# A change to a kernel

A Trainium2 kernel in raw Bass. Each change is traced through the code before it is run; then its result is given, and at the end why.

## The inputs

From the reference program:

~~~python
kernel_name = 'mk_recurrent_d1_jaxref_r4_60df3b'
~~~

The reference program's inputs, by name, type and shape:

~~~text
L0_attn_x: float32 [8, 512, 256]
L0_attn_w_q: float32 [256, 256]
L0_attn_w_k: float32 [256, 256]
L0_attn_w_v: float32 [256, 256]
L0_ffn_wqkv: float32 [2, 256, 1536]
L0_ffn_q_scale: float32 [2, 64]
L0_ffn_k_scale: float32 [2, 64]
L0_ffn_wo: float32 [2, 512, 256]
L0_ffn_ln_g: float32 [2, 256]
L0_ffn_ln_b: float32 [2, 256]
L0_ffn_w1: float32 [2, 256, 1364]
L0_ffn_b1: float32 [2, 1364]
L0_ffn_w2: float32 [2, 682, 256]
L0_ffn_b2: float32 [2, 256]
~~~

## The kernel

This version passes the check below. Parts that the changes do not touch are left out, as marked.

~~~python
from contextlib import ExitStack
import numpy as np
import concourse.bass as bass
from concourse import mybir
ALU = mybir.AluOpType
ACT = mybir.ActivationFunctionType
AX = mybir.AxisListType
F32 = mybir.dt.float32
F32R = mybir.dt.float32r
BF16 = mybir.dt.bfloat16
P = 128
B, N, D = 8, 512, 256
TT = N // P
KD = D // P
HEADS, DH = 8, 64
INNER = HEADS * DH
# ... lines 17 to 22 left out
LAYERS = 2
PAIRS = HEADS // 2
UNITS = 2 * PAIRS
QK_SCALE = 8.0
EPS = 1e-5
XW = 2 * (N + 4)
# ... lines 29 to 31 left out
def ge(engine, sem, value):
    if not isinstance(value, int) or value > 0:
        engine.wait_ge(sem, value)
def at(ap, i):
    return ap[:, bass.ds(i, 1)]
def x_view(xT, b):
    return xT[:, bass.ds(b, 1), 0:2 * X1].rearrange("p b (k c) -> p (b k) c", k=KD)[:, :, 0:N]
def h_view(xT, b):
# ... lines 40 to 45 stand in the diff
            return ctx.enter_context(nc.sbuf_tensor("w_" + name, shape, dt))
        self.io = io
        self.wq_hi = sb("wq_hi", [P, KD, 3 * INNER], F32R)
# ... lines 49 to 55 stand in the diff
        self.b1raw = sb("b1raw", [P, LAYERS, W1T])
        self.b1col = sb("b1", [P, LAYERS, W1T])
        self.b2col = sb("b2", [P, LAYERS, KD])
# ... lines 59 to 65 stand in the diff
            sp.dma_start(stage[:, k, :], self.io["wqkv"][layer, k * P:(k + 1) * P]).then_inc(self.S[f"wq_in{k}"], 16)
    def load_w1(self, sp, layer, stage):
        w1 = self.io["w1"][layer].rearrange("(k p) n -> p k n", p=P)
        sp.wait_ge(self.S["w1pad"], layer + 1)
        for s in range(2):
            sp.dma_start(stage[:, :, s * HFULL * P:(s + 1) * HFULL * P], w1[:, :, s * HID:s * HID + HFULL * P]).then_inc(self.S["w1_in"], 16)
# ... lines 72 to 78 stand in the diff
    def load_small(self, sp, scl, scls):
        io, small = self.io, self.S["small"]
        sp.dma_start(self.maskT[:, :], io["fmask"]).then_inc(small, 16)
        sp.wait_ge(self.S["b1pad"], 1)
        for l in range(LAYERS):
            sp.dma_start(self.cosT[:, l], io["fcos"]).then_inc(small, 16)
            sp.dma_start(self.sinT[:, l], io["fsin"]).then_inc(small, 16)
            for j, n in enumerate(("q_scale", "k_scale")):
                row = io[n][l:l + 1, :]
                sp.dma_start(scl[:, l, j, :], row.broadcast_to([P, DH])).then_inc(small, 16)
                for s in range(2):
                    sp.dma_start(scls[:, l, j, s * DH // 2:(s + 1) * DH // 2],
                                 row[:, (1 - s) * DH // 2:(2 - s) * DH // 2].broadcast_to([P, DH // 2])).then_inc(small, 16)
            for dst, n in ((self.gcol, "ln_g"), (self.bcol, "ln_b"), (self.b2col, "b2")):
                sp.dma_start(dst[:, l, :], io[n][l].rearrange("(k p) -> p k", p=P), allow_slow_non_contiguous=True).then_inc(small, 16)
            b1 = io["b1"][l]
            for s in range(2):
                full = b1[s * HID:s * HID + HFULL * P].rearrange("(j p) -> p j", p=P)
                sp.dma_start(self.b1raw[:, l, s * HFULL:(s + 1) * HFULL], full, allow_slow_non_contiguous=True).then_inc(small, 16)
                rest = b1[s * HID + HFULL * P:(s + 1) * HID].rearrange("(p j) -> p j", j=1)
                sp.dma_start(self.b1raw[s * GATE0:s * GATE0 + HREM, l, 2 * HFULL:W1T], rest, allow_slow_non_contiguous=True).then_inc(small, 16)
    SMALL = 16 * (1 + LAYERS * (2 + 2 * 3 + 3 + 4))
    def high_wqkv(self, act, layer, stage, k):
        act.wait_ge(self.S[f"wq_in{k}"], 16 * (layer + 1))
        act.activation(self.wq_hi[:, k, :], stage[:, k, :], ACT.Copy).then_inc(self.S["wq_hi"], 1)
    def high_w1(self, act, layer, stage, k):
        act.wait_ge(self.S["w1_in"], 64 * (layer + 1))
        act.wait_ge(self.S["small"], self.SMALL)
        act.activation(self.w1_hi[:, k, :], stage[:, k, :], ACT.Copy, scale=self.gcol[:, layer, k:k + 1]).then_inc(self.S["w1_hi"], 1)
    def low_wqkv(self, dve, layer, stage, k):
        dve.wait_ge(self.S["wq_hi"], KD * layer + k + 1)
        dve.tensor_tensor(self.wq_lo[:, k, :], stage[:, k, :], self.wq_hi[:, k, :].bitcast(F32), ALU.subtract).then_inc(self.S["wq_lo"], 1)
    def low_w1(self, dve, layer, stage, k):
# ... lines 112 to 117 stand in the diff
        for j in range(W1T):
            for k in range(KD):
                last = pe.matmul(ps[:, j:j + 1], stage[:, k, j * P:(j + 1) * P], self.bcol[:, layer, k:k + 1], start=(k == 0), stop=(k == KD - 1))
        last.then_inc(self.S["b1_ps"], 1)
    def b1_columns(self, dve, layer, ps):
        dve.wait_ge(self.S["b1_ps"], layer + 1)
        dve.tensor_tensor(self.b1col[:, layer, :], ps[:, 0:W1T], self.b1raw[:, layer, :], ALU.add).then_inc(self.S["b1_sb"], 1)
def attention_block(nc, outer, io, W, xT, ident, identb, ones, epsc):
    ctx = ExitStack()
    with ctx:
        def sb(name, shape, dt=F32):
            return ctx.enter_context(nc.sbuf_tensor(name, shape, dt))
        def pb(name):
            return ctx.enter_context(nc.psum_tensor(name, [P, 512], F32))
        def sem(name):
            return outer.enter_context(nc.semaphore("a_" + name))
        QKW = 2 * D
        stage_q = sb("aw_stage", [P, KD, 3 * INNER])
        wraw = stage_q[:, 0, :].rearrange("p (k n) -> p k n", k=3 * KD)
        whi = sb("aw_hi", [P, KD, 3 * D], F32R)
# ... lines 138 to 163 left out
        ring = [pb("a_ring0"), pb("a_ring1")]
# ... lines 165 to 173 left out
        S = {n: sem(n) for n in names}
# ... lines 175 to 188 left out
        WS = W.S
        @block.sync
        def _(sp):
            sp.dma_start(x_in[:, :, :], x_v[0]).then_inc(S["x_in0"], 16)
            for j, w in enumerate(("wq", "wk", "wv")):
                if j == 0:
                    sp.dma_start(ident[:, :], io["ident"]).then_inc(S["id_in"], 16)
                sp.dma_start(wraw[:, KD * j:KD * (j + 1), :], io[w].rearrange("(k p) d -> p k d", p=P)).then_inc(S["w_in"], 16)
            sp.dma_start(cosT[:, :, :], io["acos"]).then_inc(S["c_in"], 16)
            sp.dma_start(sinT[:, :, :], io["asin"]).then_inc(S["c_in"], 16)
            sp.dma_start(maskT[:, :], io["amask"]).then_inc(S["c_in"], 16)
            W.load_small(sp, scl, scls)
            W.load_wo(sp, 0)
            sp.wait_ge(WS["w2pad"], 1)
# ... lines 203 to 205 left out
            def step(i, front, back):
                if has_next(i, front):
                    ge(sp, S["xn"], i + 1)
                    sp.dma_start(at(x_in[:, :, :].unsqueeze(1), 0), x_v[bass.ds(i + 1, 1)].rearrange("b p t d -> p b t d")).then_inc(S["x_in0"], 16)
                if back:
                    ge(sp, S["o_sb"], TT * i)
                    sp.dma_start(s_v[bass.ds(i - 1, 1)].rearrange("b p t d -> p b t d"), O[:, :, :].unsqueeze(1)).then_inc(S["out_dma"], 16)
# ... lines 213 to 215 left out
            sp.wait_ge(S["out_dma"], 16 * (B + 1))
        @block.gpsimd
        def _(pool):
            pool.wait_ge(S["c_in"], 48)
            pool.wait_ge(WS["small"], W.SMALL)
            for l in range(LAYERS):
                for tab, s in ((W.cosT, scl), (W.sinT, scls)):
                    rows = tab[:, l].rearrange("p t j d -> p t (j d)")
                    pool.tensor_tensor(rows, rows, s[:, l].rearrange("p j d -> p (j d)").unsqueeze(1).broadcast_to([P, TT, 2 * DH]), ALU.mult).then_inc(WS["tabs"], 1)
            def step(i, front, back):
                if front:
                    for t in range(TT):
# ... lines 228 to 232 left out
                        pool.tensor_tensor(dst[:, :, :, 0], src[:, :, :, 1], tab[:, :, :, 0], ALU.mult).then_inc(S["t2_done"], 1)
                        pool.tensor_tensor(dst[:, :, :, 1], src[:, :, :, 0], tab[:, :, :, 1], ALU.mult).then_inc(S["t2_done"], 1)
            pipeline(pool, step)
        @block.scalar
        def _(act):
            act.preload_act_table_set(NLE)
            def proj(i, t):
                n = TILES * i + t
                ge(act, S["proj_ps"], n + 1)
                if t < TT:
                    ge(act, S["rot_done"], TT * i + t - 1)
                    act.activation(raw[:, t % 2, :], ring[t % 2][:, :], ACT.Copy).then_inc(S["proj_sb"], 1)
                else:
                    act.activation(V[:, t - TT, :], ring[t % 2][:, 0:D], ACT.Copy).then_inc(S["proj_sb"], 1)
# ... lines 247 to 251 left out
            def high(i):
                ge(act, S["xT_ps"], i + 1)
                for k in (1, 0):
                    act.activation(hhi[:, k, :], ring[k][:, :], ACT.Copy).then_inc(S["xT_hi"], 1)
            def copy_x(i):
                ge(act, S["xT_lo"], KD * i + 1)
                act.activation(xT[:, bass.ds(i, 1), X1:X1 + N], ring[1][:, :].unsqueeze(1), ACT.Copy).then_inc(S["xT_sb"], 1)
# ... lines 259 to 263 left out
            def out(i, t):
# ... lines 265 to 268 left out
                act.activation(O[:, t, :], psO[:, 0:D], ACT.Copy, scale=rinv[:, t:t + 1]).then_inc(S["o_sb"], 1)
            def qk_evac(i, t):
                ge(act, S["qkT_ps"], TT * i + t + 1)
                act.activation(QK[:, :, t * P:(t + 1) * P], qkT_bank[t % 2][:, :].rearrange("p (a c) -> p a c", c=P), ACT.Copy).then_inc(S["qkT_sb"], 1)
            def step(i, front, back):
# ... lines 274 to 291 left out
                if not front:
                    W.high_wqkv(act, 0, stage_q, 1)
# ... lines 294 to 304 left out
                    proj(i, 3)
                if back:
                    out(i, 3)
# ... lines 308 to 313 stand in the diff
                    proj(i, TT)
                    qk_evac(i, 2)
                    proj(i, TT + 1)
# ... lines 317 to 321 left out
            for j in range(3):
                act.wait_ge(S["w_tr"], j + 1)
                act.activation(whi[:, :, j * D:(j + 1) * D], w_bank[j][:, :].rearrange("p (k o) -> p k o", k=KD), ACT.Copy,
# ... lines 325 to 327 left out
        def _(dve):
            dve.memset(epsc[:, :], EPS).then_inc(S["consts"], 1)
            dve.memset(ones[:, :], 1.0 / D)
            dve.memset(xT[:, :, X1 - 1], 0.0)
            dve.memset(W.b1raw[:, :, :], 0.0).then_inc(WS["b1pad"], 1)
            dve.memset(W.w2[:, HFULL, :], 0.0).then_inc(WS["w2pad"], 1)
# ... lines 334 to 350 left out
            def low(i):
                ge(dve, S["xT_ps"], i + 1)
                for k in (1, 0):
                    ge(dve, S["xT_hi"], KD * i + KD - k)
                    dve.tensor_tensor(hlo[:, k, :], ring[k][:, :], hhi[:, k, :].bitcast(F32), ALU.subtract).then_inc(S["xT_lo"], 1)
                dve.tensor_copy(xT[:, bass.ds(i, 1), 0:N], ring[0][:, :].unsqueeze(1)).then_inc(S["xT_sb"], 1)
            def rotate(i, t):
                ge(dve, S["proj_sb"], TILES * i + t + 1)
                r = rot[:, t, :].rearrange("p (q d) -> p q d", q=2)
                tab = cosT[:, t, :].unsqueeze(1).broadcast_to([P, 2, D])
                dve.tensor_tensor(r, raw[:, t % 2, :].rearrange("p (q d) -> p q d", q=2), tab, ALU.mult).then_inc(S["t1_done"], 1)
                ge(dve, S["t1_done"], TT * i + t + 1)
                ge(dve, S["t2_done"], 2 * (TT * i + t + 1))
                dve.tensor_tensor(rot[:, t, :], rot[:, t, :], t2[:, t % 2, :], ALU.add).then_inc(S["rot_done"], 1)
            def maxima(i, t):
                n = TT * (i - 1) + t + 1
                ge(dve, S["s_ps"], n)
                dve.tensor_reduce(nb[:, t:t + 1], psS[t % 2][:, 0:(t + 1) * P], AX.X, ALU.max, negate=True).then_inc(S["m_bias"], 1)
# ... lines 369 to 375 left out
            def step(i, front, back):
# ... lines 377 to 380 left out
                else:
                    dve.wait_ge(S["rot_done"], TT * B)
                    dve.wait_ge(S["xn"], B)
                    dve.wait_ge(S["t2_done"], 2 * TT * B)
                    dve.memset(stage1[:, :, 2 * HFULL * P:], 0.0).then_inc(WS["w1pad"], 1)
# ... lines 386 to 395 left out
                if front:
                    rotate(i, 0)
# ... lines 398 to 404 left out
                if front:
                    rotate(i, 1)
                if back:
                    inverse(i, 3)
                    p_copy(i, 3)
                if not front:
                    for k in range(KD):
# ... lines 412 to 417 stand in the diff
                    rotate(i, 3)
            statistics(0)
            moments(0)
# ... lines 421 to 423 left out
            for j in range(3):
                dve.wait_ge(S["w_hi"], j + 1)
                part = slice(j * D, (j + 1) * D)
                dve.scalar_tensor_tensor(out=wlo[:, :, part], in0=w_bank[j][:, :].rearrange("p (k o) -> p k o", k=KD), scalar=w_scale[j],
                                         in1=whi[:, :, part].bitcast(F32), op0=ALU.mult, op1=ALU.subtract).then_inc(S["w_lo"], 1)
            pipeline(dve, step)
        @block.tensor
        def _(pe):
            pe.wait_ge(S["id_in"], 16)
            pe.wait_ge(S["w_in"], 48)
            for j in range(3):
                for k in range(KD):
                    for o in range(KD):
                        last = pe.transpose(w_bank[j][:, k * D + o * P:k * D + (o + 1) * P],
# ... lines 438 to 484 left out
            def values(i, t):
# ... lines 486 to 491 left out
                last.then_inc(S["o_ps"], 1)
            def step(i, front, back):
# ... lines 494 to 520 left out
                if not front:
                    W.b1_products(pe, 0, stage1, psT)
# ... lines 523 to 532 left out
def layers_block(nc, outer, io, W, xT, ident, identb, ones, epsc):
    ctx, stack = ExitStack(), ExitStack()
    with ctx, stack:
        def sb(name, shape, dt=F32):
            return ctx.enter_context(nc.sbuf_tensor("l_" + name, shape, dt))
        def pb(name, n=1):
            return ctx.enter_context(nc.psum_tensor("l_" + name, [P, 512 * n], F32))
# ... lines 540 to 548 stand in the diff
        probs = part(0, 0).rearrange("p (a c) -> p a c", a=2)
# ... lines 550 to 556 stand in the diff
        ssq = sb("ssq", [P, TT, 2, 2 * HEADS])
        lnq = sb("lnq", [P, TT, 2 * HEADS])
        rn = sb("rn", [P, TT, 2 * HEADS])
# ... lines 560 to 574 stand in the diff
        spare = sb("spare", [P, UNITS])
        sums = sb("sums", [P, 3, TT])
        rinv = sb("rinv", [P, 3, TT])
        ring = [pb("ring0"), pb("ring1")]
        psS = pb("psS", 2)
        psP = pb("psP", 2)
        psF = pb("psF", 2)
        scores_of = (psS, psF)
        down_of = (ring[1][:, :], psS[:, 0:N])
        proj_of = (ring[0][:, :], ring[1][:, :], psP[:, 0:N], psP[:, N:2 * N])
        hidden_of = ((psF[:, 0:N], psF[:, N:2 * N]), (ring[0][:, :], ring[1][:, :]))
# ... lines 586 to 592 stand in the diff
        xs = att[:, :, :].rearrange("p j (b t d) -> p j b t d", b=B, t=TT)
        xs_in = [sem(f"xs_in{b}") for b in range(B)]
        y_of = (psP[:, N:2 * N], psS[:, N:2 * N])
        block = stack.enter_context(nc.Block())
# ... lines 597 to 600 left out
        def pipeline(e, step):
            step(0, 0, None)
            with e.Fori(1, B - 1) as i:
                step(i, 0, 0)
            step(B - 1, 0, 0, True)
            step(B, 1, 0)
            with e.Fori(B + 1, 2 * B) as i:
                step(i, 1, 1)
            step(2 * B, None, 1)
        @block.sync
        def _(sp):
            sp.wait_ge(S["s_ps"], UNITS * B)
            W.load_wqkv(sp, 1, stage)
            sp.wait_ge(S["wo_ps"], B)
            W.load_wo(sp, 1)
            W.load_w1(sp, 1, stage1)
            sp.wait_ge(S["w2_ps"], KD * B)
            W.load_w2(sp, 1)
            sp.wait_ge(S["wo_ps"], LAYERS * B)
            for b in range(B):
                for j, n in enumerate(("x", "s")):
                    sp.dma_start(xs[:, j, b], io[n][b].rearrange("(t p) d -> p t d", p=P)).then_inc(xs_in[b], 16)
# ... lines 623 to 631 left out
            sp.wait_ge(S["out_done"], 16 * (B + 1))
        @block.gpsimd
        def _(pool):
            def add(i, t):
                n = TT * i + t + 1
                ge(pool, S["turned"], 2 * n)
                pool.tensor_tensor(rot[:, t, :], rot[:, t, :], t2[t % 2], ALU.add).then_inc(S["added"], 1)
            def scale(i, t):
# ... lines 640 to 643 left out
                pool.tensor_tensor(r, r, along(rn[:, t, :], DH), ALU.mult).then_inc(S["rot_done"], 1)
            def low(b, n):
                ge(pool, S["h_hi"], n)
                pool.tensor_tensor(hlo[:, :, :], h_view(xT, b), hhi[:, :, :].bitcast(F32), ALU.subtract).then_inc(S["h_lo"], 1)
            def step(i, la, lf, last=False):
                attn, ffn = la is not None, lf is not None
                def low_f():
                    ge(pool, S["f_hi"], i)
                    pool.tensor_tensor(flo[:, :, :], dF, fhi[:, :, :].bitcast(F32), ALU.subtract).then_inc(S["f_lo"], 1)
# ... lines 653 to 658 left out
                if attn:
# ... lines 660 to 665 left out
                    for u in range(UNITS):
                        ge(pool, S["rinv_done"], UNITS * i + u + 1)
                        inv = rinv[:, u % 3, :]
                        if u % 2:
                            pr = Pr[u % 3].rearrange("p (g c) -> p g c", g=4)
                            pool.tensor_tensor(pr, pr, along(inv, 2 * P), ALU.mult).then_inc(S["p_done"], 1)
                        else:
                            pr = Pr[u % 3].rearrange("p (h c) -> p h c", h=2)
                            inv = inv.rearrange("p (h t) -> p h t", h=2)
                            pool.tensor_tensor(pr[:, :, P:2 * P], pr[:, :, P:2 * P], inv[:, :, 0:1].broadcast_to([P, 2, P]), ALU.mult)
                            pool.tensor_tensor(pr[:, :, 2 * P:], pr[:, :, 2 * P:], inv[:, :, 1:2].broadcast_to([P, 2, 2 * P]), ALU.mult).then_inc(S["p_done"], 1)
# ... lines 677 to 679 left out
        def _(act):
            act.preload_act_table_set(NLE)
            def square_of(i, t, c):
                n = TT * i + t
                ge(act, S["proj_ps"], 3 * n + c + 1)
                ge(act, S["ssq_done"], n - 1)
                act.activation(sq[t % 2][:, c * INNER:(c + 1) * INNER], proj_of[(3 * t + c) % 4], ACT.Square).then_inc(S["sq_done"], 1)
            def inverse_norm(i, t):
                n = TT * i + t + 1
                ge(act, S["clamped"], n)
# ... lines 690 to 701 stand in the diff
            def high(b, n):
                ge(act, S["proj_ps"], 3 * TT * (n - 1))
                act.activation(hhi[:, :, :], h_view(xT, b), ACT.Copy).then_inc(S["h_hi"], 1)
            def q_evac(i, t):
                ge(act, S["qT_ps"], TT * i + t + 1)
                act.activation(QT[:, :, t * P:(t + 1) * P], psS[:, 0:512].rearrange("p (a c) -> p a c", c=P), ACT.Copy).then_inc(S["qT_sb"], 1)
            def gelu(i, j, l):
# ... lines 709 to 713 left out
                if j < HFULL:
                    act.activation(G[:, j % 2, :], gate, ACT.Gelu, bias=b1col[:, l, HFULL + j:HFULL + j + 1]).then_inc(S["gelu_done"], 1)
                else:
                    act.activation(G[0:HREM, j % 2, :], gate[GATE0:GATE0 + HREM, :], ACT.Gelu,
                                   bias=b1col[GATE0:GATE0 + HREM, l, 2 * HFULL:W1T]).then_inc(S["gelu_done"], 1)
            def p_evac(i, u):
                ge(act, S["pT_ps"], UNITS * i + u + 1)
                cols = columns_of(u)
                act.activation(PT[:, 0, cols], psP[:, 0:cols.stop - cols.start], ACT.Copy).then_inc(S["pT_sb0"], 1)
            def silu(n):
                b, c = n // KD, n % KD
                ge(act, S["y_ps"], n + 1)
# ... lines 726 to 732 stand in the diff
                for g in range(4):
                    c0 = P if u % 2 == 0 and g % 2 == 0 else 0
                    if g % 2 == 0:
                        ge(act, S["m_bias"], 2 * (UNITS * i + u) + g // 2 + 1)
# ... lines 737 to 739 left out
            def step(i, la, lf, last=False):
                attn, ffn = la is not None, lf is not None
                turn = attn and ffn and la != lf
                def square():
                    ge(act, S["d_done"], i)
                    act.activation(sqF[:, :, :], dF, ACT.Square).then_inc(S["sqF_done"], 1)
                def inverse_deviation():
                    ge(act, S["var_ps"], i)
                    act.activation(rstdF[:, :], psF[:, N:2 * N], ACT.Ln, bias=epsc[:, 0:1]).then_inc(S["lnF_done"], 1)
                    ge(act, S["lnF_done"], i)
                    act.activation(psF[:, 0:N], rstdF[:, :], ACT.Exp, scale=-0.5).then_inc(S["rstdF_done"], 1)
                def high_f():
                    ge(act, S["hn_done"], i)
                    act.activation(fhi[:, :, :], dF, ACT.Copy).then_inc(S["f_hi"], 1)
                if not attn:
# ... lines 755 to 757 left out
                    square()
# ... lines 759 to 764 left out
                    act.preload_act_table_set(SILU)
                    for n in range(10, 2 * B):
                        silu(n)
# ... lines 768 to 774 stand in the diff
                    evacuate(i, 2)
                if ffn:
                    high_f()
                if attn:
                    evacuate(i, 3)
                    inverse_norm(i, 3)
                for j in range(HT):
                    if ffn:
                        gelu(i, j, lf)
                    if attn and j < TT:
# ... lines 785 to 790 stand in the diff
                        if 3 <= u < UNITS + 3:
                            p_evac(i, u - 3)
                        if u < UNITS:
# ... lines 794 to 796 left out
                        if turn and UNITS <= u < UNITS + KD:
                            W.high_w1(act, 1, stage1, u - UNITS)
                        if last and u == UNITS + 3:
                            for k in range(KD):
                                W.high_wqkv(act, 1, stage, k)
# ... lines 802 to 804 left out
        def _(dve):
            dve.memset(U[:, HFULL, :], 0.0)
            dve.memset(ssq[:, :, 1, :], 1e-24)
            def rotate(i, t, l, between=None):
                n = TT * i + t
                for j in range(2):
                    ge(dve, S["sq_done"], 2 * n + j + 1)
                    if j == 0:
                        ge(dve, S["added"], n - 1)
                    bank, own = proj_of[(3 * t + j) % 4], slice(j * INNER, (j + 1) * INNER)
                    dve.tensor_tensor(heads_of(rot[:, t, own], HEADS), heads_of(bank, HEADS),
                                      cosT[:, l, t, j, :].unsqueeze(1).broadcast_to([P, HEADS, DH]), ALU.mult)
                    src = bank.rearrange("p (h s d) -> p h s d", h=HEADS, s=2)
                    dst = t2[t % 2][:, own].rearrange("p (h s d) -> p h s d", h=HEADS, s=2)
                    tab = sinT[:, l, t, j, :].rearrange("p (s d) -> p s d", s=2)
# ... lines 820 to 828 stand in the diff
                u = i - 1
                ge(dve, S["gelu_done"], HT * u + j + 1)
                gate, value = hidden_of[j % 2]
                if j < HFULL:
                    dve.scalar_tensor_tensor(out=U[:, j, :], in0=value, scalar=b1col[:, l, j:j + 1], in1=G[:, j % 2, :],
                                             op0=ALU.add, op1=ALU.mult).then_inc(S["u_done"], 1)
                else:
                    dve.scalar_tensor_tensor(out=U[0:HREM, j, :], in0=gate[0:HREM, :], scalar=b1col[0:HREM, l, 2 * HFULL:W1T],
                                             in1=G[0:HREM, j % 2, :], op0=ALU.add, op1=ALU.mult).then_inc(S["u_done"], 1)
            def add_ffn(i, c, l):
                ge(dve, S["w2_ps"], KD * (i - 1) + c + 1)
                xk = xT[:, bass.ds(i - 1 - B * l, 1), c * X1:c * X1 + N]
                dve.scalar_tensor_tensor(out=xk, in0=down_of[c].unsqueeze(1), scalar=b2col[:, l, c:c + 1], in1=xk,
                                         op0=ALU.add, op1=ALU.add).then_inc(S["x_ffn"], 1)
            def combine(b, few=slice(0, KD)):
# ... lines 844 to 846 left out
                g = xT[:, b, 0:2 * X1].rearrange("p (k c) -> p k c", k=KD)[:, few, 0:N].rearrange("p k (t d) -> p k t d", t=TT)
                x, s = (xs[:, j, b].rearrange("p t (k d) -> p k t d", k=KD)[:, few] for j in range(2))
                dve.tensor_tensor(g, g, s, ALU.mult).then_inc(S["prod_done"], 1)
                ge(dve, S["prod_done"], n)
                dve.tensor_tensor(x, g, x, ALU.add).then_inc(S["sum_done"], 1)
            def least_of(i, u):
# ... lines 853 to 855 left out
                for g in range(4):
                    c0 = P if u % 2 == 0 and g % 2 == 0 else 0
                    block = ps[:, g * 2 * P + c0:(g + 1) * 2 * P]
                    last = dve.tensor_tensor_reduce(out=block, in0=block, in1=maskT[:, c0:2 * P], scale=1.0, scalar=3e38, op0=ALU.add, op1=ALU.min,
# ... lines 860 to 863 left out
                ge(dve, S["exp_done"], UNITS * i + u + 1)
                dve.reciprocal(rinv[:, u % 3, :], sums[:, u % 3, :]).then_inc(S["rinv_done"], 1)
            def p_evac(i, u):
# ... lines 867 to 872 stand in the diff
            def step(i, la, lf, last=False):
# ... lines 874 to 883 stand in the diff
                    for k in range(KD):
                        last = dve.tensor_tensor(dF[:, k], dF[:, k], psF[:, 0:N], ALU.mult)
                    last.then_inc(S["hn_done"], 1)
                if not attn:
# ... lines 888 to 893 stand in the diff
                    combine(2)
                    combine(3)
                    gated(i, 0, lf)
# ... lines 897 to 901 left out
                    combine(6)
                    combine(7, slice(0, 1))
                    add_ffn(i, 1, lf)
# ... lines 905 to 913 stand in the diff
                    normalize()
                if attn:
                    rotate(i, 2, la)
                    rotate(i, 3, la)
                for j in range(HT):
                    if ffn:
                        gated(i, j, lf)
                    if attn and j < TT:
                        k_evac(i, j)
# ... lines 923 to 928 stand in the diff
                            least_of(i, u)
                        if 1 <= u <= UNITS:
                            inverse_sum(i, u - 1)
                        if u == 4 and ffn:
# ... lines 933 to 942 stand in the diff
                if attn:
                    ge(dve, S["wo_ps"], i + 1)
                    for k in range(KD):
                        xk = xT[:, bass.ds(i - B * la, 1), k * X1:k * X1 + N]
                        dve.tensor_tensor(xk, xk, psF[:, k * N:(k + 1) * N].unsqueeze(1), ALU.add).then_inc(S["x_attn"], 1)
# ... lines 948 to 954 stand in the diff
            def project(i, t):
                for c in range(3):
                    m, of = 0, 3 * t + c - 4
# ... lines 958 to 963 left out
                    for k in range(KD):
                        for a, w in ((hhi, wq_hi), (hhi, wq_lo), (hlo, wq_hi)):
                            last = pe.matmul(proj_of[(3 * t + c) % 4], a[:, k, t * P:(t + 1) * P], w[:, k, c * INNER:(c + 1) * INNER],
                                             start=(m == 0), stop=(m == 3 * KD - 1))
# ... lines 968 to 982 stand in the diff
                if j == 1 and attn:
                    ge(pe, S["turned"], 2 * TT * (i + 1))
                    ge(pe, S["v_sb"], TT * (i + 1))
# ... lines 986 to 988 left out
                for tile, bank in tiles:
                    m = 0
                    for k in range(KD):
                        for w, a in ((w1_hi, fhi), (w1_lo, fhi), (w1_hi, flo)):
# ... lines 993 to 995 left out
            def down(i, c, tiles):
                for k in tiles:
                    if c == 0 and k >= HFULL - 1:
                        ge(pe, S["u_done"], HT * (i - 1) + k + 1)
                    last = pe.matmul(down_of[c], w2[:, k, c * P:(c + 1) * P], U[:, k, :], start=(k == 0), stop=(k == HT - 1))
# ... lines 1001 to 1012 left out
            def scores(i, u):
                pair, half = u // 2, u % 2
# ... lines 1015 to 1020 left out
                for tt in range(2):
                    t = half * 2 + tt
                    c0 = 0 if t else P
                    for par in range(2):
                        rows = slice(par * DH, (par + 1) * DH)
                        last = pe.matmul(ps[:, par * 512 + tt * 2 * P + c0:par * 512 + (tt + 1) * 2 * P], QT[rows, pair, t * P:(t + 1) * P],
                                         KT[rows, pair, max(t - 1, 0) * P:(t + 1) * P], start=True, stop=True, skip_group_check=True)
                last.then_inc(S["s_ps"], 1)
            def p_transposes(i, u):
                ge(pe, S["p_done"], UNITS * i + u + 1)
                if u:
                    ge(pe, S["pT_sb0"], UNITS * i + u)
                    ge(pe, S["pT_sb1"], UNITS * i + u)
# ... lines 1034 to 1040 left out
            def values(i, pair, ffn):
                if pair == 1 and ffn:
                    ge(pe, S["x_ffn"], KD * (i - 1) + 1)
                ge(pe, S["pT_sb0"], UNITS * i + 2 * pair + 2)
                ge(pe, S["pT_sb1"], UNITS * i + 2 * pair + 2)
# ... lines 1046 to 1052 stand in the diff
                        rows, h = slice(par * DH, (par + 1) * DH), 2 * pair + par
                        last = pe.matmul(ring[pair % 2][rows, t * P:t * P + w], V[:, t, h * DH:(h + 1) * DH], PT[:, par, t * 2 * P:t * 2 * P + w],
                                         start=(t == 0), stop=(t == TT - 1), skip_group_check=True)
                last.then_inc(S["o_ps"], 1)
            def turned_back(n):
                b, c = n // KD, n % KD
                ge(pe, S["x_ffn"], KD * (B + b) + (c + 1 if b == B - 1 else KD))
                ge(pe, S["silu_done"], n - 1)
                for t in range(TT):
                    last = pe.transpose(y_of[n % 2][:, t * P:(t + 1) * P], xT[:, b, c * X1 + t * P:c * X1 + (t + 1) * P], ident[:, :])
# ... lines 1063 to 1072 stand in the diff
                attn, ffn = la is not None, lf is not None
                turn = attn and ffn and la != lf
                if not attn:
# ... lines 1076 to 1082 left out
                    for j in range(HT):
                        hidden(i, j, attn)
                    ge(pe, S["x_attn"], KD * i)
# ... lines 1086 to 1093 left out
                if turn:
                    pe.wait_ge(WS["wq_lo"], KD * LAYERS)
# ... lines 1096 to 1116 left out
                if ffn:
                    ge(pe, S["x_attn"], KD * i)
                    down(i, 0, range(0, 3))
                if attn:
                    for u in range(2, UNITS + 3):
                        if u < UNITS:
                            scores(i, u)
                        if ffn and 2 <= u <= 4:
                            down(i, 0, range(u + 1, u + 2))
                        if u >= 5 and u % 2:
                            values(i, (u - 5) // 2, ffn)
                        if u >= 3:
                            p_transposes(i, u - 3)
                        if ffn and u == UNITS - 1:
                            ge(pe, S["exp_done"], UNITS * i + UNITS - 1)
                            down(i, 1, range(0, 1))
                        if ffn and u == UNITS:
                            down(i, 1, range(1, 4))
                        if ffn and u == UNITS + 1:
                            down(i, 1, range(4, HT))
# ... lines 1137 to 1143 stand in the diff
                    if turn:
                        pe.wait_ge(WS["w1_lo"], KD * LAYERS)
# ... lines 1146 to 1152 stand in the diff
def build(nc, io):
    with ExitStack() as ctx:
        xT = ctx.enter_context(nc.sbuf_tensor("xT", [P, B, XW], F32))
        ident = ctx.enter_context(nc.sbuf_tensor("ident", [P, P], F32))
        identb = ctx.enter_context(nc.sbuf_tensor("identb", [P, P], BF16))
        ones = ctx.enter_context(nc.sbuf_tensor("ones", [P, P], F32))
        epsc = ctx.enter_context(nc.sbuf_tensor("eps", [P, 1], F32))
        W = Weights(ctx, nc, io)
        attention_block(nc, ctx, io, W, xT, ident, identb, ones, epsc)
        layers_block(nc, ctx, io, W, xT, ident, identb, ones, epsc)
def shape_constants():
    f = np.float32
    i = np.arange(D // 2, dtype=f)
    theta = np.power(f(10000.0), f(-2.0) * (i - f(1.0)) / f(D)).astype(f)
# ... lines 1167 to 1170 left out
    asin = np.stack((s, -s), axis=-1).reshape(N, D)
# ... lines 1172 to 1192 left out
NAMES = dict(x="L0_attn_x", wq="L0_attn_w_q", wk="L0_attn_w_k", wv="L0_attn_w_v", wqkv="L0_ffn_wqkv", q_scale="L0_ffn_q_scale",
             k_scale="L0_ffn_k_scale", wo="L0_ffn_wo", ln_g="L0_ffn_ln_g", ln_b="L0_ffn_ln_b", w1="L0_ffn_w1", b1="L0_ffn_b1",
             w2="L0_ffn_w2", b2="L0_ffn_b2")
def kernel(**inputs):
# ... lines 1197 to 1200 left out
    arrays, io = {}, {}
# ... lines 1202 to 1205 left out
    for key, a in arrays.items():
        io[key[3:]] = nc.dram_tensor(key, a.shape, mybir.dt.from_np(a.dtype), kind="ExternalInput").ap()
    io["s"] = nc.dram_tensor("scratch_s", (B, N, D), F32, kind="Internal").ap()
    io["out"] = nc.dram_tensor("out_dram", (B, N, D), F32, kind="ExternalOutput").ap()
# ... lines 1210 to 1212 left out
~~~

## The check

Each version is built for the chip and then run in the instruction-level simulator with its race detector on. The run must end, and the outputs must be finite and agree with the reference within bounds. A version can fail by a data race, a semaphore race, a deadlock, NaN or inf, wrong values, a read of memory that it has not written, or a refusal by the build. The simulator fills memory that was never written with NaN and refuses most reads of bytes that still belong to an earlier tile.

## Change 1, to the kernel above

~~~diff
--- before.py
+++ after.py
@@ -40,6 +40,8 @@
     return xT[:, bass.ds(b, 1), 0:2 * (X1 - 1)].rearrange("p b (k c) -> p (b k) c", k=KD)[:, :, 0:N]
 def along(ap, n):
     return ap.unsqueeze(2).broadcast_to([ap.shape[0], ap.shape[1], n])
+def up32(n):
+    return (n + 31) // 32 * 32
 class Weights:
     def __init__(self, ctx, nc, io):
         def sb(name, shape, dt=F32):
@@ -49,7 +51,10 @@
         self.wq_lo = sb("wq_lo", [P, KD, 3 * INNER], F32R)
         self.w1_hi = sb("w1_hi", [P, KD, W1T * P], F32R)
         self.w1_lo = sb("w1_lo", [P, KD, W1T * P], F32R)
-        self.wo = sb("wo", [P, INNER // P, D])
+        self.wo_hi = sb("wo_hi", [P, INNER // P, D], F32R)
+        place = up32(nc.sbuf_base)
+        self.wo_lo = sb("wo_lo", [P, INNER // P, D], F32R)
+        self.wo_raw = nc.alloc_sbuf_tensor_at("w_wo_raw", [P, INNER // P, D], F32, offset=place)
         self.w2 = sb("w2", [P, HT, D])
         self.gcol = sb("g", [P, LAYERS, KD])
         self.bcol = sb("b", [P, LAYERS, KD])
@@ -59,7 +64,7 @@
         self.cosT = sb("cos", [P, LAYERS, TT, 2, DH])
         self.sinT = sb("sin", [P, LAYERS, TT, 2, DH])
         self.maskT = sb("mask", [P, 2 * P], BF16)
-        names = ("wq_in0 wq_in1 w1_in small tabs w1pad w2pad wo_in w2_in b1pad wq_hi wq_lo w1_hi w1_lo b1_ps b1_sb").split()
+        names = ("wq_in0 wq_in1 w1_in small tabs w1pad w2pad wo_in wo_hi wo_lo w2_in b1pad wq_hi wq_lo w1_hi w1_lo b1_ps b1_sb").split()
         self.S = {n: ctx.enter_context(nc.semaphore("w_" + n)) for n in names}
     def load_wqkv(self, sp, layer, stage):
         for k in range(KD):
@@ -72,7 +77,7 @@
             c = 2 * HFULL * P + s * GATE0
             sp.dma_start(stage[:, :, c:c + HREM], w1[:, :, s * HID + HFULL * P:(s + 1) * HID]).then_inc(self.S["w1_in"], 16)
     def load_wo(self, sp, layer):
-        sp.dma_start(self.wo[:, :, :], self.io["wo"][layer].rearrange("(k p) n -> p k n", p=P)).then_inc(self.S["wo_in"], 16)
+        sp.dma_start(self.wo_raw[:, :, :], self.io["wo"][layer].rearrange("(k p) n -> p k n", p=P)).then_inc(self.S["wo_in"], 16)
     def load_w2(self, sp, layer):
         sp.dma_start(self.w2[:, 0:HFULL, :], self.io["w2"][layer, 0:HFULL * P].rearrange("(k p) n -> p k n", p=P)).then_inc(self.S["w2_in"], 16)
         sp.dma_start(self.w2[0:HREM, HFULL, :], self.io["w2"][layer, HFULL * P:HID]).then_inc(self.S["w2_in"], 16)
@@ -112,6 +117,12 @@
         dve.wait_ge(self.S["w1_hi"], KD * layer + k + 1)
         dve.scalar_tensor_tensor(out=self.w1_lo[:, k, :], in0=stage[:, k, :], scalar=self.gcol[:, layer, k:k + 1],
                                  in1=self.w1_hi[:, k, :].bitcast(F32), op0=ALU.mult, op1=ALU.subtract).then_inc(self.S["w1_lo"], 1)
+    def high_wo(self, act, layer):
+        act.wait_ge(self.S["wo_in"], 16 * (layer + 1))
+        act.activation(self.wo_hi[:, :, :], self.wo_raw[:, :, :], ACT.Copy).then_inc(self.S["wo_hi"], 1)
+    def low_wo(self, dve, layer):
+        dve.wait_ge(self.S["wo_hi"], layer + 1)
+        dve.tensor_tensor(self.wo_lo[:, :, :], self.wo_raw[:, :, :], self.wo_hi[:, :, :].bitcast(F32), ALU.subtract).then_inc(self.S["wo_lo"], 1)
     def b1_products(self, pe, layer, stage, ps):
         pe.wait_ge(self.S["w1_in"], 64 * (layer + 1))
         pe.wait_ge(self.S["small"], self.SMALL)
@@ -308,6 +319,7 @@
                 if not front:
                     for k in range(KD):
                         W.high_w1(act, 0, stage1, k)
+                    W.high_wo(act, 0)
                 if front:
                     qk_evac(i, 0)
                     qk_evac(i, 1)
@@ -412,6 +424,7 @@
                         W.low_wqkv(dve, 0, stage_q, k)
                     for k in range(KD):
                         W.low_w1(dve, 0, stage1, k)
+                    W.low_wo(dve, 0)
                     W.b1_columns(dve, 0, psT)
                 if front:
                     rotate(i, 2)
@@ -540,9 +553,10 @@
         def sem(name):
             return outer.enter_context(nc.semaphore("l_" + name))
         QKW = 2 * INNER
-        wq_hi, wq_lo, w1_hi, w1_lo, wo, w2 = W.wq_hi, W.wq_lo, W.w1_hi, W.w1_lo, W.wo, W.w2
+        wq_hi, wq_lo, w1_hi, w1_lo, w2 = W.wq_hi, W.wq_lo, W.w1_hi, W.w1_lo, W.w2
         b1col, b2col = W.b1col, W.b2col
         cosT, sinT, maskT = W.cosT, W.sinT, W.maskT
+        att_place = up32(nc.sbuf_base)
         att = sb("att", [P, 2, B * TT * D])
         def part(half, quarter, quarters=1):
             return att[:, half, quarter * 2 * QKW:(quarter + quarters) * 2 * QKW]
@@ -550,7 +564,8 @@
         tmp = part(0, 1).rearrange("p (a c) -> p a c", a=2)
         more = part(1, 3).rearrange("p (a c) -> p a c", a=2)
         sq, t2 = (more[:, 1, :], tmp[:, 0, :]), (tmp[:, 1, :], more[:, 0, :])
-        OT = tmp[:, :, :].rearrange("p a (b c) -> p (a b) c", c=N)
+        OT_hi = nc.alloc_sbuf_tensor_at("l_ot_hi", [P, PAIRS, N], F32R, offset=att_place + 8 * QKW)
+        OT_lo = nc.alloc_sbuf_tensor_at("l_ot_lo", [P, PAIRS, N], F32R, offset=att_place + 7 * 8 * QKW)
         rot = part(1, 0, 2).rearrange("p (a c) -> p a c", a=TT)
         PT = rot[:, 0:2, :]
         Pr = (probs[:, 0, :], probs[:, 1, :], rot[:, 2, :])
@@ -560,15 +575,16 @@
         hhi = sb("hhi", [P, KD, N], F32R)
         hlo = sb("hlo", [P, KD, N], F32R)
         ffn_buf = sb("ffn", [P, 6 + HT, N])
+        place = up32(nc.sbuf_base)
+        fhi = sb("fhi", [P, KD, N], F32R)
+        fhi_raw = nc.alloc_sbuf_tensor_at("l_fhi_raw", [P, KD, N], F32, offset=place)
         FW = ffn_buf[:, 0:6, :]
         stage1 = FW[:, :, :].rearrange("p a b -> p (a b)")[:, 0:KD * W1T * P].rearrange("p (k n) -> p k n", k=KD)
-        dF, sqF, G = FW[:, 0:2, :], FW[:, 2:4, :], FW[:, 4:6, :]
-        fhi = sb("fhi", [P, KD, N], F32R)
+        dF, sqF, G, rstdF = FW[:, 0:2, :], fhi_raw[:, :, :], FW[:, 4:6, :], FW[:, 2, :]
         flo = sb("flo", [P, KD, N], F32R)
-        rstdF = sb("rstdF", [P, N])
         U = ffn_buf[:, 6:6 + HT, :]
         QT = part(1, 2).rearrange("p (b c) -> p b c", b=INNER // P)
-        stage = part(1, 2, 2)[:, 0:KD * 3 * INNER].rearrange("p (k n) -> p k n", k=KD)
+        stage = att[:, 1, 3 * QKW:3 * QKW + KD * 3 * INNER].rearrange("p (k n) -> p k n", k=KD)
         KT = part(0, 2).rearrange("p (b c) -> p b c", b=INNER // P)
         V = part(0, 3).rearrange("p (t c) -> p t c", t=TT)
         nb = sb("nb", [P, 3, TT])
@@ -586,7 +602,7 @@
         names = ("h_ready "
                  "h_hi h_lo proj_ps v_sb sq_done ssq_done turned added rot_done clamped lnq_done rn_done "
                  "qT_ps qT_sb kT_ps kT_sb s_ps m_bias exp_done rinv_done p_done pT_ps "
-                 "pT_sb0 pT_sb1 o_ps o_sb wo_ps x_attn mean_ps d_done sqF_done var_ps lnF_done rstdF_done hn_done "
+                 "pT_sb0 pT_sb1 o_ps o_hi o_lo wo_ps x_attn h_sum mean_ps d_done sqF_done sq_sum var_ps lnF_done rstdF_done hn_done "
                  "f_hi f_lo w1_ps gelu_done u_done w2_ps x_ffn y_ps silu_done prod_done sum_done out_done").split()
         S = {n: sem(n) for n in names}
         WS = W.S
@@ -690,12 +706,10 @@
                 act.activation(lnq[:, t, :], lnq[:, t, :], ACT.Ln).then_inc(S["lnq_done"], 1)
                 ge(act, S["lnq_done"], n)
                 act.activation(rn[:, t, :], lnq[:, t, :], ACT.Exp, scale=-0.5).then_inc(S["rn_done"], 1)
-            def evacuate(i, t, between=None):
+            def evacuate(i, t):
                 square_of(i, t, 0)
                 if t:
                     inverse_norm(i, t - 1)
-                if between:
-                    between()
                 square_of(i, t, 1)
                 ge(act, S["proj_ps"], 3 * (TT * i + t) + 3)
                 act.activation(V[:, t, :], proj_of[(3 * t + 2) % 4], ACT.Copy).then_inc(S["v_sb"], 1)
@@ -726,7 +740,7 @@
                 act.activation(xT[:, b, c * X1:c * X1 + N], y_of[n % 2], ACT.Silu).then_inc(S["silu_done"], 1)
             def o_evac(i, pair):
                 ge(act, S["o_ps"], PAIRS * i + pair + 1)
-                act.activation(OT[:, pair, :], ring[pair % 2][:, :], ACT.Copy).then_inc(S["o_sb"], 1)
+                act.activation(OT_hi[:, pair, :], ring[pair % 2][:, :], ACT.Copy).then_inc(S["o_hi"], 1)
             def softmax(i, u):
                 ge(act, S["pT_ps"], UNITS * i + u - 2)
                 ps = scores_of[u % 2]
@@ -768,7 +782,9 @@
                     return
                 if attn:
                     evacuate(i, 0)
-                    evacuate(i, 1, square if ffn else None)
+                    if ffn:
+                        square()
+                    evacuate(i, 1)
                 if attn and ffn:
                     inverse_deviation()
                 if attn:
@@ -785,6 +801,8 @@
                         q_evac(i, j)
                     if attn and j == 1:
                         high((i + 1) % B, i + 2)
+                    if turn and j == TT:
+                        W.high_wo(act, 1)
                 if attn:
                     act.preload_act_table_set(NLE)
                     for u in range(UNITS + 5):
@@ -820,9 +838,9 @@
                     for s in range(2):
                         last = dve.tensor_tensor(dst[:, :, s, :], src[:, :, 1 - s, :], tab[:, s, :].unsqueeze(1).broadcast_to([P, HEADS, DH // 2]), ALU.mult)
                     last.then_inc(S["turned"], 1)
-                dve.tensor_reduce(ssq[:, t, 0, :], sq[t % 2].rearrange("p (h d) -> p h d", d=DH), AX.X, ALU.add).then_inc(S["ssq_done"], 1)
                 if between:
                     between()
+                dve.tensor_reduce(ssq[:, t, 0, :], sq[t % 2].rearrange("p (h d) -> p h d", d=DH), AX.X, ALU.add).then_inc(S["ssq_done"], 1)
                 ge(dve, S["ssq_done"], n + 1)
                 dve.tensor_reduce(lnq[:, t, :], ssq[:, t].rearrange("p a c -> p c a"), AX.X, ALU.max).then_inc(S["clamped"], 1)
             def gated(i, j, l):
@@ -867,6 +885,9 @@
                 ge(dve, S["pT_ps"], UNITS * i + u + 1)
                 cols = columns_of(u)
                 dve.tensor_copy(PT[:, 1, cols], psP[:, 512:512 + cols.stop - cols.start]).then_inc(S["pT_sb1"], 1)
+            def o_low(i, pair):
+                ge(dve, S["o_hi"], PAIRS * i + pair + 1)
+                dve.tensor_tensor(OT_lo[:, pair, :], ring[pair % 2][:, :], OT_hi[:, pair, :].bitcast(F32), ALU.subtract).then_inc(S["o_lo"], 1)
             def k_evac(i, t):
                 ge(dve, S["kT_ps"], TT * i + t + 1)
                 dve.tensor_copy(KT[:, :, t * P:(t + 1) * P], psS[:, 512:1024].rearrange("p (a c) -> p a c", c=P)).then_inc(S["kT_sb"], 1)
@@ -874,10 +895,14 @@
                 attn, ffn = la is not None, lf is not None
                 turn = attn and ffn and la != lf
                 def less_mean():
+                    ge(dve, S["h_ready"], i)
                     ge(dve, S["mean_ps"], i)
                     for k in range(KD):
                         last = dve.tensor_tensor(dF[:, k], dF[:, k], psF[:, 0:N], ALU.subtract)
                     last.then_inc(S["d_done"], 1)
+                def sum_squares():
+                    ge(dve, S["sqF_done"], i)
+                    dve.tensor_tensor(sqF[:, 0, :], sqF[:, 0, :], sqF[:, 1, :], ALU.add).then_inc(S["sq_sum"], 1)
                 def normalize():
                     ge(dve, S["rstdF_done"], i)
                     ge(dve, S["d_done"], i)
@@ -888,6 +913,7 @@
                     less_mean()
                     combine(0)
                     combine(1)
+                    sum_squares()
                     normalize()
                     ge(dve, S["f_hi"], i)
                     dve.tensor_tensor(flo[:, :, :], dF, fhi[:, :, :].bitcast(F32), ALU.subtract).then_inc(S["f_lo"], 1)
@@ -905,9 +931,9 @@
                     combine(7, slice(1, 2))
                     return
                 if attn:
-                    rotate(i, 0, la)
+                    rotate(i, 0, la, less_mean if ffn else None)
                 if attn and ffn:
-                    less_mean()
+                    sum_squares()
                 if attn:
                     rotate(i, 1, la)
                 if attn and ffn:
@@ -923,6 +949,7 @@
                 if turn:
                     ge(dve, S["u_done"], HT * i)
                     dve.memset(stage1[:, :, 2 * HFULL * P:], 0.0).then_inc(WS["w1pad"], 1)
+                    W.low_wo(dve, 1)
                 if attn:
                     for u in range(UNITS + 3):
                         if u < UNITS:
@@ -933,10 +960,14 @@
                             add_ffn(i, 0, lf)
                         if u >= 3:
                             p_evac(i, u - 3)
+                        if u >= 6 and u % 2 == 0:
+                            o_low(i, u // 2 - 3)
                         if turn and UNITS <= u < UNITS + KD:
                             W.low_w1(dve, 1, stage1, u - UNITS)
                 if ffn:
                     add_ffn(i, 1, lf)
+                if attn:
+                    o_low(i, PAIRS - 1)
                 if last:
                     for k in range(KD):
                         W.low_wqkv(dve, 1, stage, k)
@@ -948,7 +979,9 @@
                     if turn:
                         W.b1_columns(dve, 1, psS[:, N:2 * N])
                     ge(dve, S["x_attn"], KD * (i + 1))
-                    dve.tensor_scalar(dF, h_view(xT, i - B * la), 1.0, None, ALU.mult).then_inc(S["h_ready"], 1)
+                    h = h_view(xT, i - B * la)
+                    dve.tensor_tensor(rstdF[:, :].unsqueeze(1), h[:, 0:1, :], h[:, 1:2, :], ALU.add).then_inc(S["h_sum"], 1)
+                    dve.tensor_scalar(dF, h, 1.0, None, ALU.mult).then_inc(S["h_ready"], 1)
             pipeline(dve, step)
         @block.tensor
         def _(pe):
@@ -968,15 +1001,11 @@
                             m += 1
                     last.then_inc(S["proj_ps"], 1)
             def mean(i):
-                ge(pe, S["h_ready"], i)
-                for k in range(KD):
-                    last = pe.matmul(psF[:, 0:N], ones[:, :], dF[:, k], start=(k == 0), stop=(k == KD - 1))
-                last.then_inc(S["mean_ps"], 1)
+                ge(pe, S["h_sum"], i)
+                pe.matmul(psF[:, 0:N], ones[:, :], rstdF[:, :], start=True, stop=True).then_inc(S["mean_ps"], 1)
             def variance(i):
-                ge(pe, S["sqF_done"], i)
-                for k in range(KD):
-                    last = pe.matmul(psF[:, N:2 * N], ones[:, :], sqF[:, k, :], start=(k == 0), stop=(k == KD - 1))
-                last.then_inc(S["var_ps"], 1)
+                ge(pe, S["sq_sum"], i)
+                pe.matmul(psF[:, N:2 * N], ones[:, :], sqF[:, 0, :], start=True, stop=True).then_inc(S["var_ps"], 1)
             def hidden(i, j, attn):
                 u = i - 1
                 ge(pe, S["f_lo"], i)
@@ -1046,7 +1075,7 @@
                 if pair == 0:
                     ge(pe, S["v_sb"], TT * (i + 1))
                 if pair >= 2:
-                    ge(pe, S["o_sb"], PAIRS * i + pair - 1)
+                    ge(pe, S["o_lo"], PAIRS * i + pair - 1)
                 for t in range(TT):
                     w = 2 * P if t < TT - 1 else P
                     for par in range(2):
@@ -1063,10 +1092,11 @@
                 last.then_inc(S["y_ps"], 1)
             def output(i, pairs):
                 for a in pairs:
-                    ge(pe, S["o_sb"], PAIRS * i + a + 1)
+                    ge(pe, S["o_lo"], PAIRS * i + a + 1)
                     for c in range(KD):
-                        last = pe.matmul(psF[:, c * N:(c + 1) * N], wo[:, a, c * P:(c + 1) * P], OT[:, a, :],
-                                         start=(a == 0), stop=(a == PAIRS - 1))
+                        for m, (w, o) in enumerate(((W.wo_hi, OT_hi), (W.wo_hi, OT_lo), (W.wo_lo, OT_hi))):
+                            last = pe.matmul(psF[:, c * N:(c + 1) * N], w[:, a, c * P:(c + 1) * P], o[:, a, :],
+                                             start=(a == 0 and m == 0), stop=(a == PAIRS - 1 and m == 2))
                 if PAIRS - 1 in pairs:
                     last.then_inc(S["wo_ps"], 1)
             def step(i, la, lf, last=False):
@@ -1137,7 +1167,7 @@
                         if turn and u == UNITS + 1:
                             W.b1_products(pe, 1, stage1, psS[:, N:2 * N])
                     if turn:
-                        pe.wait_ge(WS["wo_in"], 16 * LAYERS)
+                        pe.wait_ge(WS["wo_lo"], LAYERS)
                     output(i, range(0, 1))
                     values(i, PAIRS - 1, ffn)
                     output(i, range(1, PAIRS))
@@ -1146,7 +1176,7 @@
                         pe.wait_ge(WS["w2_in"], 32 * LAYERS)
             pe.wait_ge(WS["wq_lo"], KD)
             pe.wait_ge(WS["w1_lo"], KD)
-            pe.wait_ge(WS["wo_in"], 16)
+            pe.wait_ge(WS["wo_lo"], 1)
             pe.wait_ge(WS["w2_in"], 32)
             pipeline(pe, step)
         stack.close()
~~~

### Trace

1. The hunks in order.
- `up32` is added.
- `wo` becomes `wo_hi`, `wo_lo` (F32R) and `wo_raw`, placed at `place`, where `wo_lo` starts.
- Semaphores `wo_hi`, `wo_lo` are added. `load_wo` fills `wo_raw`. `high_wo` (ScalarE) and `low_wo` (VectorE) are added, and both are called for layer 0 in the attention tail.
- `OT` becomes `OT_hi` (att byte 8192) and `OT_lo` (att byte 57344).
- `fhi_raw` shares `fhi`; `sqF` moves there, `rstdF` moves to `FW[:, 2, :]`, and `stage` moves to att half 1, elements 3072..6143.
- `o_sb` is replaced by `o_hi`/`o_lo`; `h_sum`, `sq_sum` are new.
- `square()` moves between `evacuate(i,0)` and `evacuate(i,1)`. `less_mean` moves into `rotate(i,0)`, before the ssq reduce. `sum_squares` and `o_low` are added.
- `mean` and `variance` shrink to one matmul each. `output` does three products per tile. The PE waits move from `wo_in` to `wo_lo`.

2. Space. Assume HID=682, so HFULL=5, HT=6, W1T=11 (those lines are left out).
- xT 33024, with ident, identb, ones and eps 1312: 34336.
- wq pair 24576: 58912. w1 pair 22528: 81440. wo pair 8192: 89632. w2 6144: 95776.
- Small columns 288: 96064. cos/sin 8192: 104256. mask 512: 104768.
- att 65536: 170304. hhi/hlo 8192: 178496. ffn 24576: 203072. fhi/flo 8192: 211264.
- ssq, lnq, rn 1024: 212288. nb, spare, sums, rinv 224: 212512.

The Trainium skill's SBUF page gives about 208 KiB usable, about 212,800 bytes. That leaves about 300 bytes, so it fits. The attention phase grows by 4096, and its total cannot be formed from the printed lines.

3. `wo_raw` over `wo_lo`. `high_wo` waits `wo_in` 16 and `low_wo` waits `wo_hi` 1. The subtract reads and writes the same addresses element for element, and tensor_tensor has no two-port mode, so no half is overwritten early. For layer 1 the DMA is issued after `sp.wait_ge(S["wo_ps"], B)`, so all layer 0 reads of `wo_lo` and `wo_hi` are finished. ScalarE writes `wo_hi` only after `wo_in` reaches 32. PE then waits `wo_lo` 2 before output(B). The alias depends on `up32` matching the allocator's rounding, which is not printed.

4. Could layer 1's conversion hang? In step B, ScalarE reaches j==4 and waits `wo_in` 32. SP needs only `wo_ps` 8, signalled in step 7. VectorE's `low_wo` comes after the gated loop and waits `wo_hi` 2, while ScalarE's own path to it runs through gelu 0..4, q_evac 0..3 and `high`, none of which waits for `low_wo`. There is no cycle.

5. `OT_hi` and `OT_lo`. One quarter is 2048 elements, 8192 bytes. `OT_hi` is exactly `tmp`; `OT_lo` is exactly `more`, holding `t2[1]` and `sq[0]`. Can `o_low(i,0)` overwrite a live `t2[1]`? Pool's adds precede its `p_done` work, and `o_ps` follows `p_done` through the transposes, so those reads are done. `sq[0]` was read earlier by VectorE itself, which then waited `ssq_done` n+1 in `rotate`, so that read is complete, and the next step's write waits for `proj_ps` 3n+1. Old `t2[0]`, also inside `OT`, relied on that same projection coming after output(i) on PE; matmuls complete in program order. PE has also waited every `o_lo`, so the subtract's write is ordered before the square's.

6. Moved `stage`. Elements 3072..4095 are `rot[:, 3, :]`, and 4096..6143 are QT. `PT` is rows 0 and 1, `Pr[2]` is row 2, and `OT_lo` starts at 6144. SP waits `s_ps` 64, by which time the transposes of `rot[:,3]` and the reads of QT are complete. Next writers: rotate(8,3) is VectorE's and waits `sq_done`, which follows projections that PE starts only after it waited `wq_lo` 4; q_evac also comes after PE waited `wq_lo` 4. Both are closed.

7. `ring` banks. values(pair 2) at u=9 waits `o_lo` 4i+1, and `o_low(0)` itself waited `o_hi`, so both readers are finished. The last pairs are covered by output, which waits `o_lo` 4i+1..4i+4. `o_low` takes one PSUM input and one SBUF input, which is legal.

8. Softmax loop cycle. VectorE u=6 runs least_of(6), inverse_sum(5), p_evac(3), o_low(0). `o_hi` needs values(0) at PE u=5, which needs units 0 and 1 evacuated. ScalarE's softmax(6) needs least_of(6), already issued ahead. At u=8, o_low(1) needs values(1) from PE u=7. At u=10, o_low(2) needs values(2) from PE u=9, which needs p_evac(5) from VectorE u=8. After add_ffn(i,1), o_low(3) needs values(3), which needs p_evac(7) at u=10 and `o_lo` 4i+2. The calls of `o_evac` are left out; a bound of UNITS+5 admits pair 3 at u=12. In the last attention layer-0 step, `high_wqkv` at u=11 waits on DMA only.

9. `rstdF` in FW row 2 (elements 1024..1535), inside `stage1`. At the end of step i-1 VectorE writes h0+h1, and PE mean(i) waits `h_sum` i. The Ln write waits `var_ps`, which is behind mean on PE. The next sum write comes after normalize waited `rstdF_done`. In turn step B, DMA overwrites row 2 only after `w1pad` 2. The closing sum follows `low_w1` and `b1_columns`, so ScalarE and PE readers are done. G is rows 4 and 5.

10. `sqF` on `fhi`. square(i) overwrites `fhi` of step i-1. PE's last hidden matmul is before `w1_ps`, which gelu(5) waited for; Pool's low_f is before `f_lo`, which hidden waited for. `high_f` then waits `hn_done`, behind `rstdF_done`, `var_ps` and `sq_sum`. The chain holds.

11. Moved less_mean. In rotate(i,0) it comes after `turned`, needing `mean_ps`. Bank reuse by project(1) needs t=0's `sq_done` and `turned`, already given. square() needs `d_done`, and evacuate(0) precedes it. square_of(i,1,0) waits `ssq_done` 4i, satisfied by earlier steps. sum_squares follows rotate(0), and ScalarE's square does not wait for `clamped` there. PE could not previously have put mean beyond project(2)'s need for t=1, so no cycle forms. `dF` reuse is safe: less_mean waits `h_ready` i, and PE no longer reads `dF`.

12. Step 2B: combine(0) and combine(1) now stand before sum_squares, so variance waits on silu 0..3. PE's order there is left out. ScalarE has three unseen lines before square() and later does silu(10..15). Six unseen lines after it match one more silu and the NLE, deviation, high_f and gelu work, so silu 0..8 most likely precede square. The old variance waited for that square, hence PE's turned_back for those n precedes variance. This is an inference, not a printed line.

13. Values. ones holds 1/D, so ones·(h0+h1) equals the old two-pass mean. hi·hi + hi·lo + lo·hi drops only lo·lo. Start and stop fall on the first and last of twelve products per bank. F32R operands are paired with F32R.

14. Weighing. No printed chain breaks. The riskiest new access is `OT_lo` over `sq[0]`/`t2[1]`, closed by `ge(pe, S["o_lo"], PAIRS * i + a + 1)` with in-order PE before the next projection. Residual risk lies in the margin of about 300 bytes, allocator rounding and step 2B's hidden order. The forecast is a pass.

Verdict before the run: it passes the check (chance of passing: 83 in 100).

### Result

The version passed the check.

## Why change 1 passed

A near version failed with a data race:

~~~text
RaceCondition: Single-core race (core 0)
WRITE(l_ot_lo_1319) without proper synchronization with prior op WRITE(l_att) that updates w_wq_in1 to 32, but this WRITE only waited on w_wq_in1 >= 16. The prior op is SDMA packets on HWDGE queue of SP (qSPDynamicHW) engines 0,1,2,3,4,5,6,7,8,9,10,11,12,13,14,15 (#64 on engine 0).
Prior Instruction I-1326 :  SP DMACopy out=[dt.float32@l_att_set+13824:[[16384, 128], [1, 1536]]] in=[dt.float32@in_wqkv_set+589824:[[1536, 128], [1, 1536]]] queue=qSPDynamicHW mode=Copy oob_is_err=True cce_op=AluOpType.bypass single_packet=False ant_dge_precooked=True  update:S[w_wq_in1]+=16
[cut]
~~~

From that version to this one:

~~~diff
--- before.py
+++ after.py
@@ -585,5 +585,5 @@
         U = ffn_buf[:, 6:6 + HT, :]
         QT = part(1, 2).rearrange("p (b c) -> p b c", b=INNER // P)
-        stage = part(1, 2, 2)[:, 0:KD * 3 * INNER].rearrange("p (k n) -> p k n", k=KD)
+        stage = att[:, 1, 3 * QKW:3 * QKW + KD * 3 * INNER].rearrange("p (k n) -> p k n", k=KD)
         KT = part(0, 2).rearrange("p (b c) -> p b c", b=INNER // P)
         V = part(0, 3).rearrange("p (t c) -> p t c", t=TT)
~~~

The riskiest spot is `stage`, the landing area for the layer 1 `wqkv` DMA. With `QKW` = 1024, `OT_lo` sits at byte `7 * 8 * QKW` = 57344, which is element 6144 of att half 1, and runs to 8191. SP starts the DMA after `sp.wait_ge(S["s_ps"], UNITS * B)`, count 64. The last `o_low` calls of step 7 can still be ahead then, and they wait on `o_hi`, not on the DMA.

In the near version, `part(1, 2, 2)[:, 0:KD * 3 * INNER]` covered elements 4096..7167. Its k=1 half, 5632..7167, starts at flat element 13824, the offset in the message, and shares 6144..7167 with `l_ot_lo`. Hence that WRITE had only `w_wq_in1` >= 16 behind it, while the DMA raises the count to 32.

The line `stage = att[:, 1, 3 * QKW:3 * QKW + KD * 3 * INNER]` covers 3072..6143 and ends where `OT_lo` begins. It takes in `rot[:, 3, :]` and QT, whose last PE reads precede `s_ps` 64. `Pr[2]` (2048..3071) and `PT` lie below it. The rule, that a write overlapping a DMA's write needs an ordering wait, comes from the message; the ranges come from the code.

On a chip. No chip run of this version is shown, and a pass in the simulator leaves that open.

The trace in hindsight. Step 6 decided it: it placed `stage` at 3072..6143, noted that `OT_lo` starts at 6144, and gave `s_ps` 64 as the end of the reads of `rot[:,3]` and QT. The sum of 212512 in step 2 recounts, with about 300 bytes left, though it takes HID=682 and allocator rounding from unprinted lines. The run settles that the space and the alias in step 3 are accepted, and that step 12's hidden order of silu and variance does not hang. Steps 8, 10 and 12 rested partly on left-out lines. The last step named `OT_lo` over `sq[0]`/`t2[1]` as riskiest; the near run points to the neighbouring `stage`/`OT_lo` border instead, which step 6 had closed.

To carry over. When a buffer is moved into reused memory, compute its element range against every DMA staging view in the same tensor. Then check that the wait which starts the DMA follows the last access to each range it covers.
